# Building the per-block GNN weight matrices with column-tiled matmuls and on-chip DMA regrouping in place of PE transposes

A Trainium2 kernel in Tile, reviewed for correctness before it was run.

## The reference

~~~python
import numpy as np
import jax
import jax.numpy as jnp
def _softmax(x, axis=-1):
    return jax.nn.softmax(x, axis=axis)
def _gelu(x):
    return jax.nn.gelu(x, approximate=True)
def _silu(x):
    return jax.nn.silu(x)
def _sigmoid(x):
    return jax.nn.sigmoid(x)
def _layernorm(x, axis=-1, eps=1e-05):
    m = jnp.mean(x, axis=axis, keepdims=True)
    v = jnp.var(x, axis=axis, keepdims=True)
    return (x - m) / jnp.sqrt(v + eps)
def _scatter_add(tgt, idx, src, axis=0):
    return tgt.at[idx].add(src)
def _segment_sum(src, seg, n):
    return jax.ops.segment_sum(src, seg, n)
kernel_name = 'mk_gnn_ffn_d1_gnn_r8_b6500b'
def setup_inputs(seed: int=0):
    np.random.seed(seed)
    _w = jnp.asarray
    def _rec_inputs():
        import jax
        import jax.numpy as jnp
        _gk = jax.random.key(seed)
        x = -0.0002928 + 1 * jax.random.normal(jax.random.fold_in(_gk, 1), (2048, 256), jnp.float32)
        _s = jax.random.randint(jax.random.fold_in(_gk, 2), (32768,), 0, 2048, jnp.int32)
        _d = jax.random.randint(jax.random.fold_in(_gk, 3), (32768,), 0, 2048, jnp.int32)
        _loop = jnp.arange(2048, dtype=jnp.int32)
        src = jnp.concatenate([_s, _d, _loop])
        dst = jnp.concatenate([_d, _s, _loop])
        _o = jnp.argsort(dst, stable=True)
        src = src[_o]
        dst = dst[_o]
        edge_weight = 0.000469736 + 0.999927 * jax.random.normal(jax.random.fold_in(_gk, 12), (67584,), jnp.float32)
        node_vec1 = jax.random.uniform(jax.random.fold_in(_gk, 13), (2048, 1), jnp.float32, 0.0, 1)
        return (x, src, dst, edge_weight, node_vec1)
    x, src, dst, edge_weight, node_vec1 = _rec_inputs()
    def _L0_gnn_setup():
        import jax, jax.numpy as jnp
        import numpy as np
        IN_FEATURES = 2048
        OUT_FEATURES = 2048
        NNZ = 125000
        BATCH = 256
        key = jax.random.key(seed)
        k1, k2, k3 = jax.random.split(key, 3)
        x = jax.random.normal(k1, (IN_FEATURES, BATCH), dtype=jnp.float32)
        values = jax.random.normal(k2, (NNZ,), dtype=jnp.float32)
        indices = jax.random.randint(k3, (2, NNZ), 0, OUT_FEATURES, dtype=jnp.int64)
        bias = jnp.zeros((OUT_FEATURES, 1), dtype=jnp.float32)
        return {'x': x, 'values': values, 'indices': indices, 'bias': bias}
    _L0_gnn_all = _L0_gnn_setup()
    _L0_gnn_in = {k: v for k, v in _L0_gnn_all.items() if k in ()}
    del _L0_gnn_all
    def _L0_ffn_setup():
        import jax, jax.numpy as jnp
        import numpy as np
        TOP_K = 2
        LN_EPS = 1e-05
        key = jax.random.key(seed)
        ks = jax.random.split(key, 8)
        B, S, D, E, H = (16, 1024, 256, 8, 1024)
        x = jax.random.normal(ks[0], (B, S, D), dtype=jnp.float32)
        Wr = jax.random.normal(ks[1], (D, E), dtype=jnp.float32) * 0.1
        br = jnp.zeros((E,), dtype=jnp.float32)
        ln_g = jnp.ones((E, D), dtype=jnp.float32)
        ln_b = jnp.zeros((E, D), dtype=jnp.float32)
        W1 = jax.random.normal(ks[2], (E, D, H), dtype=jnp.float32) * (1.0 / np.sqrt(D))
        b1 = jnp.zeros((E, H), dtype=jnp.float32)
        W2 = jax.random.normal(ks[3], (E, H, D), dtype=jnp.float32) * (1.0 / np.sqrt(H))
        b2 = jnp.zeros((E, D), dtype=jnp.float32)
        return {'x': x, 'Wr': Wr, 'br': br, 'ln_g': ln_g, 'ln_b': ln_b, 'W1': W1, 'b1': b1, 'W2': W2, 'b2': b2}
    _L0_ffn_all = _L0_ffn_setup()
    _L0_ffn_in = {k: v for k, v in _L0_ffn_all.items() if k in ('Wr', 'br', 'ln_g', 'ln_b', 'W1', 'b1', 'W2', 'b2')}
    del _L0_ffn_all
    return {'x': x, 'src': src, 'dst': dst, 'edge_weight': edge_weight, 'node_vec1': node_vec1, 'L0_ffn_Wr': _L0_ffn_in['Wr'], 'L0_ffn_br': _L0_ffn_in['br'], 'L0_ffn_ln_g': _L0_ffn_in['ln_g'], 'L0_ffn_ln_b': _L0_ffn_in['ln_b'], 'L0_ffn_W1': _L0_ffn_in['W1'], 'L0_ffn_b1': _L0_ffn_in['b1'], 'L0_ffn_W2': _L0_ffn_in['W2'], 'L0_ffn_b2': _L0_ffn_in['b2']}
def reference(x, src, dst, edge_weight, node_vec1, L0_ffn_Wr, L0_ffn_br, L0_ffn_ln_g, L0_ffn_ln_b, L0_ffn_W1, L0_ffn_b1, L0_ffn_W2, L0_ffn_b2):
    import jax
    import jax.numpy as jnp
    def _L0_gnn_ref(x, values, indices, bias):
        import jax, jax.numpy as jnp
        import numpy as np
        IN_FEATURES = 2048
        OUT_FEATURES = 2048
        NNZ = 125000
        BATCH = 256
        row = indices[0]
        col = indices[1]
        gathered = values[:, None] * x[col]
        out = jax.ops.segment_sum(gathered, row, num_segments=OUT_FEATURES)
        return out + bias
    def _L0_ffn_ref(x, Wr, br, ln_g, ln_b, W1, b1, W2, b2):
        import jax, jax.numpy as jnp
        import numpy as np
        TOP_K = 2
        LN_EPS = 1e-05
        B, S, D = x.shape
        N = B * S
        xt = x.reshape(N, D)
        logits = xt @ Wr + br
        probs = jax.nn.softmax(logits, axis=-1)
        top_p, top_idx = jax.lax.top_k(probs, TOP_K)
        weights = top_p / top_p.sum(axis=-1, keepdims=True)
        mu = xt.mean(axis=-1, keepdims=True)
        var = ((xt - mu) ** 2).mean(axis=-1, keepdims=True)
        xn = (xt - mu) * jax.lax.rsqrt(var + LN_EPS)
        xe = xn[None, :, :] * ln_g[:, None, :] + ln_b[:, None, :]
        h = jax.nn.gelu(jnp.einsum('end,edh->enh', xe, W1) + b1[:, None, :], approximate=False)
        y = jnp.einsum('enh,ehd->end', h, W2) + b2[:, None, :]
        y_tok = jnp.transpose(y, (1, 0, 2))
        sel = jnp.take_along_axis(y_tok, top_idx[:, :, None], axis=1)
        out = (weights[:, :, None] * sel).sum(axis=1)
        return out.reshape(B, S, D)
    edge_index = jnp.stack([src, dst])
    x = x + _L0_gnn_ref(_layernorm(x, axis=-1), edge_weight, edge_index, node_vec1)
    x = x + _L0_ffn_ref(_layernorm(x, axis=-1)[None], L0_ffn_Wr, L0_ffn_br, L0_ffn_ln_g, L0_ffn_ln_b, L0_ffn_W1, L0_ffn_b1, L0_ffn_W2, L0_ffn_b2)[0]
    return x
~~~

## The kernel before

This version passed the check below.

~~~python
from contextlib import ExitStack
import concourse.bass as bass
import concourse.tile as tile
from concourse import mybir
from concourse._compat import with_exitstack
from concourse.bass import ds
from concourse.masks import make_identity
F32 = mybir.dt.float32
BF16 = mybir.dt.bfloat16
I32 = mybir.dt.int32
AF = mybir.ActivationFunctionType
OP = mybir.AluOpType
AX = mybir.AxisListType
PSUM = bass.MemoryType.PSUM
DRAM = bass.MemoryType.DRAM
WAITS = mybir.DependencyInfo(mybir.DependencyClass.Sync, mybir.DependencyReason.DATA)
P = 128
EPS = 1e-5
@with_exitstack
def kernel_body(
    ctx: ExitStack,
    tc: tile.TileContext,
    x: bass.AP,
    src: bass.AP,
    dst: bass.AP,
    edge_weight: bass.AP,
    node_vec1: bass.AP,
    Wr: bass.AP,
    br: bass.AP,
    ln_g: bass.AP,
    ln_b: bass.AP,
    W1: bass.AP,
    b1: bass.AP,
    W2: bass.AP,
    b2: bass.AP,
    out: bass.AP,
):
    nc = tc.nc
    N, D = x.shape
    NE, _, H = W1.shape
    E = src.shape[0]
    NB = N // P
    EJ = E // P
    KD = D // P
    KH = H // P
    GC = 2
    NG = N // GC
    GQ = NG // P
    RK = NB * GC
    GB = P // GC
    GH = GB // 2
    CB = 4
    TS = 256
    TT = TS // P
    NS = 2 * N // TS + NE - 1
    RW = D + 8
    AHEAD = 2
    consts = ctx.enter_context(tc.tile_pool(name="consts", bufs=1))
    small = ctx.enter_context(tc.tile_pool(name="small", bufs=2))
    dram = ctx.enter_context(tc.tile_pool(name="dram", bufs=1, space=DRAM))
    gnn = ctx.enter_context(ExitStack())
    xpool = gnn.enter_context(tc.tile_pool(name="xpool", bufs=1))
    first_i = xpool.tile([P, 1], I32, name="first_i")
    nc.sync.dma_start(first_i, dst.rearrange("(p j) -> p j", p=P)[:, 0:1])
    acc = consts.tile([P, NB, D], F32, name="acc")
    xv = x.rearrange("(b p) d -> p b d", p=P)
    xn_sb = xpool.tile([P, NB, D], F32, name="xn_sb")
    for q in range(4):
        s = slice(q * NB // 4, (q + 1) * NB // 4)
        (nc.sync, nc.scalar)[q % 2].dma_start(acc[:, s, :], xv[:, s, :])
    nv_rows = small.tile([NB, P], F32, name="nv_rows", bufs=1)
    nc.sync.dma_start(nv_rows, node_vec1.rearrange("(b p) o -> b (p o)", p=P))
    b1_rows = small.tile([NE * KH, P], F32, name="b1_rows", bufs=1)
    nc.sync.dma_start(b1_rows, b1.rearrange("e (c p) -> (e c) p", p=P))
    g_rows = small.tile([NE * KD, P], F32, name="g_rows", bufs=1)
    nc.sync.dma_start(g_rows, ln_g.rearrange("e (k p) -> (e k) p", p=P))
    be_rows = small.tile([NE * KD, P], F32, name="be_rows", bufs=1)
    nc.sync.dma_start(be_rows, ln_b.rearrange("e (k p) -> (e k) p", p=P))
    b2_sb = consts.tile([NE, D], F32, name="b2_sb")
    nc.scalar.dma_start(b2_sb, b2)
    wr_sb = consts.tile([P, KD, NE], F32, name="wr_sb")
    nc.scalar.dma_start(wr_sb, Wr.rearrange("(k p) e -> p k e", p=P))
    br_sb = consts.tile([P, NE], F32, name="br_sb")
    nc.scalar.dma_start(br_sb, bass.AP(tensor=br.tensor, offset=br.offset, ap=[[0, P], [1, NE]]))
    ident = consts.tile([P, P], F32, name="ident")
    make_identity(nc, ident)
    jp = consts.tile([P, P], I32, name="jp")
    nc.gpsimd.iota(jp, pattern=[[1, P]], base=0, channel_multiplier=-1)
    before = consts.tile([P, P], F32, name="before")
    nc.vector.tensor_scalar(before, jp, 0.0, None, op0=OP.is_gt)
    ones = consts.tile([P, P], F32, name="ones")
    nc.vector.memset(ones, 1.0)
    iota_p = consts.tile([P, P], F32, name="iota_p")
    nc.gpsimd.iota(iota_p, pattern=[[1, P]], base=0, channel_multiplier=0,
                   allow_small_or_imprecise_dtypes=True)
    eps_sb = consts.tile([P, 1], F32, name="eps_sb")
    nc.vector.memset(eps_sb, EPS)
    keep = consts.tile([P, NE, NB], F32, name="keep")
    nc.vector.memset(keep, 1.0)
    nc.vector.memset(keep[:, :, 0:1], 0.0)
    tok = consts.tile([P, NB], F32, name="tok")
    nc.gpsimd.iota(tok, pattern=[[P, NB]], base=0, channel_multiplier=1,
                   allow_small_or_imprecise_dtypes=True)
    spare_r = consts.tile([P, TT], F32, name="spare_r")
    nc.gpsimd.iota(spare_r, pattern=[[P, TT]], base=N, channel_multiplier=1,
                   allow_small_or_imprecise_dtypes=True)
    slot_e = consts.tile([P, NS], F32, name="slot_e")
    slot_i = consts.tile([1, NS + 1], I32, name="slot_i")
    xe_d = dram.tile([NS * TS, RW], F32, name="xe_d")
    y_d = dram.tile([N + TS, D], F32, name="y_d")
    cols_d = dram.tile([NE, P, KH + 2 * KD], F32, name="cols_d")
    none = consts.tile([P, RW], F32, name="none")
    nc.vector.memset(none, 0.0)
    nc.vector.memset(none[:, D:D + 2], -1.0)
    fv = xe_d.rearrange("(p r) c -> p r c", p=P)
    nr = NS * TS // P
    iota_b = consts.tile([P, P], BF16, name="iota_b")
    nc.vector.tensor_copy(iota_b, iota_p)
    col0 = consts.tile([P, GQ], F32, name="col0")
    nc.gpsimd.iota(col0, pattern=[[GC * P, GQ]], base=0, channel_multiplier=GC,
                   allow_small_or_imprecise_dtypes=True)
    gid = consts.tile([P, GQ], F32, name="gid")
    nc.vector.tensor_scalar(gid, col0, 1.0 / GC, None, op0=OP.mult)
    win = gnn.enter_context(tc.tile_pool(name="win", bufs=1))
    valid = win.tile([P, GQ, P], F32, name="valid")
    one_d = lambda t: t.rearrange("(e o) -> e o", o=1)
    wins = [None] * GQ
    runs = [None] * GQ
    find = gnn.enter_context(tc.tile_pool(name="find", bufs=1))
    blk = find.tile([P, GQ], F32, name="blk")
    blk_i = find.tile([P, GQ], I32, name="blk_i")
    at = find.tile([P, GQ], F32, name="at")
    at_i = find.tile([P, GQ], I32, name="at_i")
    def find_blocks(pf, q0, q1):
        less = find.tile([P, GQ, P], F32, name="less")
        l = less[:, q0:q1, :]
        nc.vector.tensor_tensor(l, pf[:, None, :].to_broadcast([P, q1 - q0, P]),
                                col0[:, q0:q1, None].to_broadcast([P, q1 - q0, P]), OP.is_lt)
        nc.vector.tensor_reduce(blk[:, q0:q1], l, AX.X, OP.add)
        nc.vector.tensor_scalar(blk[:, q0:q1], blk[:, q0:q1], -1.0, 0.0, op0=OP.add, op1=OP.max)
        nc.vector.tensor_copy(blk_i[:, q0:q1], blk[:, q0:q1])
    def get_run(q):
        runs[q] = find.tile([P, EJ], I32, name="run", bufs=4)
        nc.gpsimd.indirect_dma_start(
            out=runs[q],
            out_offset=None,
            in_=dst.rearrange("(p j) -> p j", p=P),
            in_offset=bass.IndirectOffsetOnAxis(ap=blk_i[:, q:q + 1], axis=0),
        )
    def get_win(q):
        low = find.tile([P, EJ], F32, name="low")
        a = at[:, q:q + 1]
        nc.vector.tensor_scalar(low, runs[q], col0[:, q:q + 1], 0.0, op0=OP.is_lt, op1=OP.add,
                                accum_out=a)
        nc.vector.scalar_tensor_tensor(a, blk[:, q:q + 1], float(EJ), a, op0=OP.mult, op1=OP.add)
        nc.vector.tensor_scalar(at_i[:, q:q + 1], a, float(E - P), None, op0=OP.min)
        wins[q] = []
        for name, t, dt in (("s", src, I32), ("d", dst, I32), ("w", edge_weight, F32)):
            w = win.tile([P, P], dt, name=f"win_{name}{q}")
            nc.gpsimd.indirect_dma_start(
                out=w,
                out_offset=None,
                in_=one_d(t),
                in_offset=bass.IndirectOffsetOnAxis(ap=at_i[:, q:q + 1], axis=0),
            )
            wins[q].append(w)
    def new_stats(name):
        return (small.tile([P, NB, 6], F32, name="bn"), small.tile([P, NB, 2], F32, name=name))
    def block_stats(bn, mv, t, blocks):
        for b in blocks:
            nc.vector.bn_stats(bn[:, b, :], t[:, b, :])
            nc.vector.bn_aggr(mv[:, b, :], bn[:, b, :])
    def root(mv, name):
        sd = small.tile([P, NB], F32, name="sd")
        nc.scalar.activation(sd, mv[:, :, 1], AF.Sqrt, bias=eps_sb, scale=1.0)
        rs = small.tile([P, NB], F32, name=name + "r")
        nc.vector.reciprocal(rs, sd)
        return rs
    def stats(t, name):
        bn, mv = new_stats(name)
        block_stats(bn, mv, t, range(NB))
        return mv, root(mv, name)
    def normed(o, t, mv, rs, b):
        nc.vector.tensor_scalar(o, t, mv[:, b, 0:1], rs[:, b:b + 1],
                                op0=OP.subtract, op1=OP.mult)
    with ExitStack() as st:
        pool = lambda name, bufs, **k: st.enter_context(tc.tile_pool(name=name, bufs=bufs, **k))
        prep = pool("prep", 2)
        keys = pool("keys", 3)
        hotl = pool("hotl", 3)
        hotr = pool("hotr", 2)
        rowsp = pool("rowsp", 2)
        colsp = pool("colsp", CB + 2)
        ps_k = pool("ps_k", 1, space=PSUM)
        ps_a = pool("ps_a", 2, space=PSUM)
        ps_t = pool("ps_t", 1, space=PSUM)
        ps_s = pool("ps_s", 2, space=PSUM)
        two = lambda t, g, n: t[:, g * GH:(g + 1) * GH, None, :].to_broadcast([P, GH, n // 2, 2])
        pair = lambda n: iota_b[:, None, :n].rearrange("p o (n t) -> p o n t", t=2) \
                                            .to_broadcast([P, GH, n // 2, 2])
        fetched = []
        def make_keys(q):
            s_i, d_i, w_i = wins[q]
            g_i = prep.tile([P, P], I32, name="g_i")
            nc.vector.tensor_scalar(g_i, d_i, 1, None, op0=OP.arith_shift_right)
            nc.vector.tensor_scalar(valid[:, q, :], g_i, gid[:, q:q + 1], None, op0=OP.is_equal)
            b_i = prep.tile([P, P], I32, name="b_i")
            nc.vector.tensor_scalar(b_i, s_i, 7, None, op0=OP.arith_shift_right)
            f = prep.tile([P, 3, P], F32, name="f")
            st = nc.vector.scalar_tensor_tensor(f[:, 0, :], b_i, -float(P), s_i, op0=OP.mult,
                                           op1=OP.add)
            fetched.append(st.ins.name)
            cl = prep.tile([P, P], F32, name="cl")
            nc.vector.tensor_scalar(cl, d_i, col0[:, q:q + 1], None, op0=OP.subtract)
            nc.vector.scalar_tensor_tensor(f[:, 1, :], b_i, float(GC), cl, op0=OP.mult, op1=OP.add)
            nc.vector.tensor_mul(f[:, 2, :], w_i, valid[:, q, :])
            pk = ps_k.tile([P, 3, P], F32, name="pk")
            for i in range(3):
                nc.tensor.transpose(pk[:, i, :], f[:, i, :], ident)
            k2 = keys.tile([P, 2, P, 2], BF16, name="k2")
            for i in range(2):
                nc.scalar.copy(k2[:, i], pk[:, i, :, None].to_broadcast([P, P, 2]))
            w2 = keys.tile([P, 3, P, 2], BF16, name="w2")
            rest = pk[:, 2, :]
            for i in range(3):
                nc.scalar.copy(w2[:, i], rest[:, :, None].to_broadcast([P, P, 2]))
                if i < 2:
                    r = prep.tile([P, P], F32, name=f"r{i}")
                    nc.vector.tensor_tensor(r, rest, w2[:, i, :, 0], OP.subtract)
                    rest = r
            return k2, w2
        def make_rows(cb, k2, w2):
            ar = rowsp.tile([P, NB, P], F32, name="ar")
            ar_v = ar.rearrange("p b (g c) -> p b g c", c=GC)
            for h in range(2):
                g = cb % GC * 2 + h
                hl = hotl.tile([P, GH, P], BF16, name="hl")
                nc.vector.tensor_tensor(hl.rearrange("p g (n t) -> p g n t", t=2),
                                        two(k2[:, 0], g, P), pair(P), OP.is_equal)
                eq = hotr.tile([P, GH, RK], BF16, name="eq")
                eq_v = eq.rearrange("p g (n t) -> p g n t", t=2)
                nc.vector.tensor_tensor(eq_v, two(k2[:, 1], g, RK), pair(RK), OP.is_equal)
                hr = hotr.tile([P, 3, GH, RK], BF16, name="hr")
                for i in range(3):
                    st = nc.vector.tensor_tensor(hr[:, i].rearrange("p g (n t) -> p g n t", t=2),
                                                 eq_v, two(w2[:, i], g, RK), OP.mult)
                hots.append(st.ins)
                pa = ps_a.tile([P, GH, RK], F32, name="pa")
                for j in range(GH):
                    for i in range(3):
                        nc.tensor.matmul(pa[:, j, :], hl[:, j, :], hr[:, i, j, :],
                                         start=(i == 0), stop=(i == 2))
                nc.scalar.copy(ar_v[:, :, h * GH:(h + 1) * GH, :],
                               pa.rearrange("p g (b c) -> p b g c", c=GC))
            return ar
        def make_cols(ar):
            ac = colsp.tile([P, NB, P], F32, name="ac")
            for b in range(0, NB, 4):
                pt = ps_t.tile([P, 4, P], F32, name="pt")
                for i in range(4):
                    nc.tensor.transpose(pt[:, i, :], ar[:, b + i, :], ident)
                nc.scalar.copy(ac[:, b:b + 4, :], pt)
            return ac
        def add_blocks(cb, acs):
            for b in range(0, NB, 2):
                pa = ps_s.tile([P, 2, D], F32, name="py1")
                for i in range(2):
                    for c, ac in enumerate(acs):
                        nc.tensor.matmul(pa[:, i, :], ac[:, b + i, :], xn_sb[:, cb + c, :],
                                         start=(c == 0), stop=(c == len(acs) - 1))
                if cb:
                    nc.vector.tensor_add(acc[:, b:b + 2, :], acc[:, b:b + 2, :], pa)
                else:
                    for i in range(2):
                        nc.vector.scalar_tensor_tensor(
                            acc[:, b + i, :], acc[:, b + i, :], nv_c[:, b + i:b + i + 1],
                            pa[:, i, :], op0=OP.add, op1=OP.add)
        hots = []
        rows_of, cols_of = {}, {}
        with tc.manual_schedule(engines={mybir.EngineType.DVE, mybir.EngineType.Pool,
                                         mybir.EngineType.PE}):
            first = find.tile([P, 1], F32, name="first")
            nc.vector.tensor_copy(first, first_i)
            diag = find.tile([P, P], F32, name="diag")
            nc.vector.tensor_scalar(diag, ident, first, None, op0=OP.mult)
            pf = ps_s.tile([P, 2, D], F32, name="py1")[:, 0, :P]
            nc.tensor.matmul(pf, ones, diag, start=True, stop=True)
            find_blocks(pf, 0, 1)
            get_run(0)
            find_blocks(pf, 1, GQ)
            get_run(1)
            bn, mv = new_stats("mvx")
            block_stats(bn, mv, acc, range(0, 4))
            get_win(0)
            block_stats(bn, mv, acc, range(4, 8))
            get_win(1)
            get_run(2)
            get_run(3)
            block_stats(bn, mv, acc, range(8, 10))
            kept = [make_keys(0)]
            rows_of[0] = make_rows(0, *kept[0])
            kept.append(make_keys(1))
            block_stats(bn, mv, acc, range(10, NB))
            rs = root(mv, "mvx")
            shift = small.tile([P, NB], F32, name="shift", bufs=1)
            nc.vector.scalar_tensor_tensor(shift, mv[:, :, 0], -1.0, rs, op0=OP.mult, op1=OP.mult)
        with tc.issue_after(hots[0]):
            tr = ps_k.tile([P, 3, P], F32, name="pk").rearrange("p a b -> p (a b)")
            nt = NE * KH + 2 * NE * KD + NB
            cols = consts.tile([P, nt], F32, name="cols")
            o = 0
            for rows in (b1_rows, g_rows, be_rows, nv_rows):
                n = rows.shape[0]
                nc.tensor.transpose(tr[:, o:o + n], rows, ident[:n, :n])
                o += n
            nc.scalar.copy(cols, tr[:, :nt])
            nv_c = cols[:, NE * (KH + 2 * KD):]
            by_e = consts.tile([P, NE, KH + 2 * KD], F32, name="by_e")
            o = 0
            for lo, n in ((0, KH), (KH, KD), (KH + KD, KD)):
                nc.vector.tensor_copy(by_e[:, :, lo:lo + n],
                                      cols[:, o:o + NE * n].rearrange("p (e n) -> p e n", n=n))
                o += NE * n
        filled = []
        for cb in range(NB + 2):
            if 0 < cb < NB:
                rows_of[cb] = make_rows(cb, *kept[cb // GC])
            q = cb // GC + 1
            if cb % GC == 0 and 2 <= q + 1 < GQ:
                with tc.issue_after(hots[-1]):
                    get_win(q + 1)
                    if q + 3 < GQ:
                        get_run(q + 3)
            if cb % GC == 1 and q + 1 < GQ:
                with tc.issue_after(hots[-1]):
                    kept.append(make_keys(q + 1))
            if cb == 0:
                for b in range(NB):
                    nc.scalar.activation(xn_sb[:, b, :], acc[:, b, :], AF.Identity,
                                         bias=shift[:, b:b + 1], scale=rs[:, b:b + 1])
            if cb == NB - 2:
                for o, i in ((fv, none[:, None, :].to_broadcast([P, nr, RW])),
                             (cols_d.rearrange("e p c -> p e c"), by_e)):
                    ld = nc.sync.dma_start(o, i)
                    tc.add_manual_dep(ld.ins, fetched[-1], WAITS, reason="the edges first")
                    filled.append(ld)
            if cb >= 2 and cb % CB == 1:
                add_blocks(cb - 1 - CB, [cols_of.pop(c) for c in range(cb - 1 - CB, cb - 1)])
            if cb >= 1 and cb - 1 < NB:
                cols_of[cb - 1] = make_cols(rows_of.pop(cb - 1))
    used = small.tile([P, 1], F32, name="used", bufs=1)
    nc.vector.tensor_reduce(used, valid, AX.XY, OP.add)
    used_i = small.tile([1, 1], I32, name="used_i", bufs=1)
    with tc.tile_pool(name="ps_used", bufs=1, space=PSUM) as ps_used:
        pu = ps_used.tile([P, 1], F32, name="pu")
        nc.tensor.matmul(pu, ones, used, start=True, stop=True)
        nc.vector.tensor_copy(used_i, pu[0:1, :])
    _, (n_used,) = nc.values_load_multi_w_load_instructions(
        used_i, min_val=0, max_val=E,
        skip_runtime_bounds_check_because="a count of edges",
    )
    xn_d = dram.tile([N, D], F32, name="xn_d")
    off = small.tile([P, NB], F32, name="off", bufs=1)
    nc.gpsimd.iota(off, pattern=[[-P, NB]], base=0, channel_multiplier=0,
                   allow_small_or_imprecise_dtypes=True)
    with tc.If(n_used < E):
        nc.sync.dma_start(xn_d.rearrange("(b p) d -> p b d", p=P), xn_sb)
        nc.sync.dma_start(acc, xv)
        for b in range(NB):
            nc.vector.tensor_scalar(acc[:, b, :], acc[:, b, :], nv_c[:, b:b + 1], None, op0=OP.add)
        by_tile = lambda t: t.rearrange("(t p o) -> t p o", p=P, o=1)
        with tc.tile_pool(name="any", bufs=2) as anyp, tc.tile_pool(
            name="ps_any", bufs=2, space=PSUM
        ) as ps_any, tc.For_i(0, E // P, 1) as t:
            cells = []
            for name, a, dt in (("s_t", src, I32), ("d_t", dst, I32), ("w_t", edge_weight, F32)):
                cell = anyp.tile([P, 1], dt, name=name)
                nc.sync.dma_start(cell, by_tile(a)[ds(t, 1)].rearrange("t p o -> (t p) o"))
                cells.append(cell)
            s_t, d_t, w_t = cells
            g = anyp.tile([P, D], F32, name="g")
            nc.gpsimd.indirect_dma_start(
                out=g,
                out_offset=None,
                in_=xn_d[:, :],
                in_offset=bass.IndirectOffsetOnAxis(ap=d_t, axis=0),
            )
            s_f = anyp.tile([P, 1], F32, name="s_f")
            nc.vector.tensor_copy(s_f, s_t)
            s_b = anyp.tile([P, NB], F32, name="s_b")
            nc.vector.tensor_scalar(s_b, off, s_f, None, op0=OP.add)
            for b in range(NB):
                hot = anyp.tile([P, P], F32, name="hot")
                nc.vector.tensor_scalar(hot, iota_p, s_b[:, b:b + 1], w_t, op0=OP.is_equal,
                                        op1=OP.mult)
                ps = ps_any.tile([P, D], F32, name="ps")
                nc.tensor.matmul(ps, hot, g, start=True, stop=True)
                nc.vector.tensor_add(acc[:, b, :], acc[:, b, :], ps)
    gnn.close()
    with tc.tile_pool(name="route", bufs=1) as route, tc.tile_pool(
        name="xtT", bufs=3
    ) as xtTp, tc.tile_pool(name="ps_tr", bufs=3, space=PSUM) as ps_tr, tc.tile_pool(
        name="ps_lg", bufs=1, space=PSUM
    ) as ps_lg, tc.tile_pool(name="ps_b2", bufs=2, space=PSUM) as ps_b2:
        xt = route.tile([P, NB, D], F32, name="xt")
        xrow = route.tile([P, NB, RW], F32, name="xrow")
        nc.vector.tensor_copy(xrow[:, :, D + 4:D + 5], tok[:, :, None])
        nc.vector.memset(xrow[:, :, D + 5:], 0.0)
        nc.sync.dma_start(y_d[N:, :].rearrange("(t p) d -> p t d", p=P),
                          none[:, None, :D].to_broadcast([P, TT, D]))
        mv, rs = stats(acc, "mva")
        for b in range(NB):
            normed(xt[:, b, :], acc[:, b, :], mv, rs, b)
        lg = ps_lg.tile([P, NB, NE], F32, name="lg")
        for b in range(NB):
            pt = ps_tr.tile([P, KD, P], F32, name="pt")
            for k in range(KD):
                nc.tensor.transpose(pt[:, k, :], xt[:, b, k * P:(k + 1) * P], ident)
            xtT = xtTp.tile([P, KD, P], F32, name="xtT")
            nc.scalar.copy(xtT, pt)
            for k in range(KD):
                nc.tensor.matmul(lg[:, b, :], xtT[:, k, :], wr_sb[:, k, :],
                                 start=(k == 0), stop=(k == KD - 1))
        mv, rs = stats(xt, "mvt")
        for b in range(NB):
            normed(xrow[:, b, :D], xt[:, b, :], mv, rs, b)
        full = [P, NB, NE]
        io = iota_p[:, None, :NE].to_broadcast(full)
        z = route.tile(full, F32, name="z")
        nc.vector.tensor_add(z, lg, br_sb[:, None, :].to_broadcast(full))
        top = route.tile([P, 2, NB], F32, name="top")
        nc.vector.tensor_reduce(top[:, 0, :], z, AX.X, OP.max)
        nc.vector.tensor_sub(z, z, top[:, 0, :, None].to_broadcast(full))
        ex = route.tile(full, F32, name="ex")
        nc.scalar.activation(ex, z, AF.Exp)
        left = route.tile(full, F32, name="left")
        nc.vector.tensor_copy(left, ex)
        hits = []
        for i in range(2):
            nc.vector.tensor_reduce(top[:, i, :], left, AX.X, OP.max)
            other = route.tile(full, F32, name=f"other{i}")
            nc.vector.tensor_tensor(other, left, top[:, i, :, None].to_broadcast(full),
                                    OP.is_lt)
            nc.vector.scalar_tensor_tensor(other, other, float(NE), io, op0=OP.mult, op1=OP.add)
            first = xrow[:, :, D + i]
            nc.vector.tensor_reduce(first, other, AX.X, OP.min)
            hit = route.tile(full, F32, name=f"hit{i}")
            nc.vector.tensor_tensor(hit, io, xrow[:, :, D + i:D + i + 1].to_broadcast(full),
                                    OP.is_equal)
            hits.append(hit)
            if i == 0:
                nc.vector.scalar_tensor_tensor(left, hit, -2.0, left, op0=OP.mult, op1=OP.add)
        sel = route.tile(full, F32, name="sel")
        nc.vector.tensor_add(sel, hits[0], hits[1])
        pc = ps_lg.tile([P, 2, NB * NE], F32, name="pc")
        sel_f = sel.rearrange("p b e -> p (b e)")
        nc.tensor.matmul(pc[:, 0, :], before, sel_f, start=True, stop=True)
        nc.tensor.matmul(pc[:, 1, :], ones, sel_f, start=True, stop=True)
        tot = route.tile([P, NE, NB], F32, name="tot_e")
        nc.vector.tensor_copy(tot, pc[:, 1, :].rearrange("p (b e) -> p e b", e=NE))
        run = route.tile([P, NE, NB], F32, name="run")
        nc.vector.tensor_tensor_scan(run.rearrange("p e b -> p (e b)"),
                                     keep.rearrange("p e b -> p (e b)"),
                                     tot.rearrange("p e b -> p (e b)"), 0.0,
                                     op0=OP.mult, op1=OP.add)
        ns_i = route.tile([P, NE], I32, name="ns_i")
        nc.vector.tensor_scalar(ns_i, run[:, :, NB - 1], float(TS - 1), None, op0=OP.add)
        nc.vector.tensor_scalar(ns_i, ns_i, TS.bit_length() - 1, None, op0=OP.arith_shift_right)
        ns = route.tile([P, NE], F32, name="ns")
        nc.vector.tensor_copy(ns, ns_i)
        upto_e = route.tile([P, NE], F32, name="upto_e")
        nc.vector.tensor_tensor_scan(upto_e, ones[:, :NE], ns, 0.0, op0=OP.mult, op1=OP.add)
        nc.vector.tensor_sub(run, run, tot)
        from_e = route.tile([P, NE], F32, name="from_e")
        nc.vector.tensor_sub(from_e, upto_e, ns)
        nc.vector.tensor_scalar(from_e, from_e, float(TS), None, op0=OP.mult)
        nc.vector.tensor_add(run, run, from_e[:, :, None].to_broadcast([P, NE, NB]))
        row = route.tile(full, F32, name="row")
        nc.vector.tensor_tensor(row, pc[:, 0, :].rearrange("p (b e) -> p b e", e=NE),
                                run.rearrange("p e b -> p b e"), OP.add)
        rows = route.tile([P, 2, NB], F32, name="rows")
        for i in range(2):
            nc.vector.tensor_mul(hits[i], hits[i], row)
            nc.vector.tensor_reduce(rows[:, i, :], hits[i], AX.X, OP.add)
        rows_i = route.tile([P, 2, NB], I32, name="rows_i")
        nc.vector.tensor_copy(rows_i, rows)
        both = route.tile([P, NB], F32, name="both")
        nc.vector.tensor_add(both, top[:, 0, :], top[:, 1, :])
        share = route.tile([P, NB], F32, name="share")
        nc.vector.reciprocal(share, both)
        for i in range(2):
            nc.vector.tensor_mul(xrow[:, :, D + 2 + i], top[:, i, :], share)
        sent = []
        for b in range(NB):
            for i in range(2):
                st = nc.gpsimd.indirect_dma_start(
                    out=xe_d[:, :],
                    out_offset=bass.IndirectOffsetOnAxis(ap=rows_i[:, i, b:b + 1], axis=0),
                    in_=xrow[:, b, :],
                    in_offset=None,
                )
                tc.declare_no_dep(st.ins, group="sent", reason="rows are unique")
                tc.add_to_no_dep_group("sent", st.ins)
                for f in filled:
                    tc.add_manual_dep(st.ins, f.ins.name, WAITS, reason="empty rows first")
                sent.append(st.ins.name)
        nc.vector.tensor_scalar(slot_e, iota_p[:, :NS], upto_e[:, 0:1], None, op0=OP.is_ge)
        for e in range(1, NE - 1):
            nc.vector.scalar_tensor_tensor(slot_e, iota_p[:, :NS], upto_e[:, e:e + 1], slot_e,
                                           op0=OP.is_ge, op1=OP.add)
        nc.vector.tensor_copy(slot_i[:, :NS], slot_e[0:1, :])
        nc.vector.tensor_copy(slot_i[:, NS:NS + 1], upto_e[0:1, NE - 1:NE])
        nc.vector.tensor_mul(ex, ex, sel)
        wgt = route.tile(full, F32, name="wgt")
        nc.vector.tensor_mul(wgt, ex, share[:, :, None].to_broadcast(full))
        wgtT = route.tile([NE, NB, P], F32, name="wgtT")
        for q in range(NB // 4):
            pt = ps_tr.tile([P, 4, P], F32, name="pt")
            for i in range(4):
                nc.tensor.transpose(pt[:NE, i, :], wgt[:, 4 * q + i, :], ident)
            nc.scalar.copy(wgtT[:, 4 * q:4 * q + 4, :], pt[:NE])
        for b in range(NB):
            pb = ps_b2.tile([P, D], F32, name="pb")
            nc.tensor.matmul(pb, wgtT[:, b, :], b2_sb, start=True, stop=True)
            nc.vector.tensor_add(acc[:, b, :], acc[:, b, :], pb)
            if b % 4 == 3:
                nc.scalar.dma_start(
                    y_d[:N, :].rearrange("(b p) d -> p b d", p=P)[:, b - 3:b + 1, :],
                    acc[:, b - 3:b + 1, :])
    with tc.tile_pool(name="wpool", bufs=1) as wpool, tc.tile_pool(
        name="slot", bufs=2
    ) as slotp, tc.tile_pool(name="ps_x", bufs=1, space=PSUM) as ps_x, tc.tile_pool(
        name="ps_h", bufs=4, space=PSUM
    ) as ps_h, tc.tile_pool(name="ps_y", bufs=2, space=PSUM) as ps_y:
        _, offs = nc.values_load_multi_w_load_instructions(
            slot_i[0:1, :NS], engines=[mybir.EngineType.SP], min_val=0, max_val=NE - 1,
            skip_runtime_bounds_check_because="a count of at most NE - 1 ends",
        )
        _, (n_slots,) = nc.values_load_multi_w_load_instructions(
            slot_i[0:1, NS:NS + 1], min_val=N * 2 // TS, max_val=NS,
            skip_runtime_bounds_check_because="the sum of the experts' slots",
        )
        xe_v = xe_d.rearrange("(s t p) c -> s p t c", t=TT, p=P)
        sets = []
        for i in range(AHEAD + 1):
            sets.append((
                wpool.tile([P, TT, RW], F32, name=f"xs{i}"),
                wpool.tile([P, KD, H], F32, name=f"w1_{i}"),
                wpool.tile([P, KH, D], F32, name=f"w2_{i}"),
                wpool.tile([P, KH + 2 * KD], F32, name=f"ec{i}"),
            ))
        heads = []
        for i in range(2):
            heads.append((
                wpool.tile([P, KD, TS], F32, name=f"xeT{i}"),
                wpool.tile([P, TT], F32, name=f"wt{i}"),
                wpool.tile([P, TT], I32, name=f"to_i{i}"),
            ))
        def load_slot(s):
            if s >= NS:
                return
            e = ds(offs[s], 1)
            xs, w1, w2, ec = sets[s % len(sets)]
            nc.sync.dma_start(w1, W1[e].rearrange("o (k p) h -> p (o k) h", p=P))
            nc.sync.dma_start(ec, cols_d[e].rearrange("o p c -> p (o c)"))
            if s == 0:
                load_rows(s, xs)
            nc.sync.dma_start(w2, W2[e].rearrange("o (c p) d -> p (o c) d", p=P))
            if s:
                load_rows(s, xs)
        def load_rows(s, xs):
            ld = nc.sync.dma_start(xs, xe_v[s])
            for name in sent:
                tc.add_manual_dep(ld.ins, name, WAITS, reason="reads what it wrote")
        def head(s):
            if s >= NS:
                return
            xs, w1, w2, ec = sets[s % len(sets)]
            xeT, wt, to_i = heads[s % 2]
            pt = ps_x.tile([P, KD, TS], F32, name="px")
            for t in range(TT):
                for k in range(KD):
                    nc.tensor.transpose(pt[:, k, t * P:(t + 1) * P],
                                        xs[:, t, k * P:(k + 1) * P], ident)
            for k in range(KD):
                nc.vector.tensor_scalar(xeT[:, k, :], pt[:, k, :], ec[:, KH + k:KH + k + 1],
                                        ec[:, KH + KD + k:KH + KD + k + 1],
                                        op0=OP.mult, op1=OP.add)
            mine = slotp.tile([P, TT, 2], F32, name="mine")
            nc.vector.tensor_scalar(mine, xs[:, :, D:D + 2], slot_e[:, s:s + 1], None,
                                    op0=OP.is_equal)
            wr = slotp.tile([P, TT, 2], F32, name="wr")
            nc.vector.tensor_mul(wr, mine, xs[:, :, D + 2:D + 4])
            nc.vector.tensor_reduce(wt, wr, AX.X, OP.add)
            any_ = slotp.tile([P, TT], F32, name="any")
            nc.vector.tensor_reduce(any_, mine, AX.X, OP.add)
            to = slotp.tile([P, TT], F32, name="to")
            nc.vector.tensor_sub(to, xs[:, :, D + 4], spare_r)
            nc.vector.tensor_mul(to, to, any_)
            nc.vector.tensor_add(to_i, to, spare_r)
        def run_slot(s):
            xs, w1, w2, ec = sets[s % len(sets)]
            xeT, wt, to_i = heads[s % 2]
            hT = slotp.tile([P, KH, TS], F32, name="hT")
            for c in range(KH):
                ph = ps_h.tile([P, TS], F32, name="ph")
                for k in range(KD):
                    nc.tensor.matmul(ph, w1[:, k, c * P:(c + 1) * P], xeT[:, k, :],
                                     start=(k == 0), stop=(k == KD - 1))
                nc.scalar.activation(hT[:, c, :], ph, AF.Gelu, bias=ec[:, c:c + 1], scale=1.0)
            head(s + 1)
            for t in range(TT):
                py = ps_y.tile([P, D], F32, name="py")
                for c in range(KH):
                    nc.tensor.matmul(py, hT[:, c, t * P:(t + 1) * P], w2[:, c, :],
                                     start=(c == 0), stop=(c == KH - 1))
                ys = slotp.tile([P, D], F32, name="ys")
                nc.vector.tensor_scalar(ys, py, wt[:, t:t + 1], None, op0=OP.mult)
                st = nc.gpsimd.indirect_dma_start(
                    out=y_d[:, :],
                    out_offset=bass.IndirectOffsetOnAxis(ap=to_i[:, t:t + 1], axis=0),
                    in_=ys,
                    in_offset=None,
                    compute_op=OP.add,
                )
                tc.declare_no_dep(st.ins, group=f"slot{s}", reason="rows are unique in a slot")
                tc.add_to_no_dep_group(f"slot{s}", st.ins)
        SURE = N * 2 // TS
        for s in range(AHEAD):
            load_slot(s)
        head(0)
        for s in range(SURE):
            load_slot(s + AHEAD)
            run_slot(s)
        with ExitStack() as nest:
            for s in range(SURE, NS):
                nest.enter_context(tc.If(n_slots > s))
                load_slot(s + AHEAD)
                run_slot(s)
    for q in range(4):
        s = slice(q * N // 4, (q + 1) * N // 4)
        (nc.sync, nc.scalar)[q % 2].dma_start(out[s, :], y_d[s, :])
_INS = ["x", "src", "dst", "edge_weight", "node_vec1", "L0_ffn_Wr", "L0_ffn_br", "L0_ffn_ln_g",
        "L0_ffn_ln_b", "L0_ffn_W1", "L0_ffn_b1", "L0_ffn_W2", "L0_ffn_b2"]
def kernel(**inputs):
    import numpy as np
    import concourse.bacc as bacc
    from concourse.bass_utils import run_bass_kernel_spmd
    nc = bacc.Bacc("TRN2", target_bir_lowering=False, num_devices=1)
    arrays, args = {}, []
    for name in _INS:
        a = np.ascontiguousarray(inputs[name])
        arrays[f"in_{name}"] = a
        args.append(nc.dram_tensor(f"in_{name}", a.shape, mybir.dt.from_np(a.dtype),
                                   kind="ExternalInput").ap())
    args.append(nc.dram_tensor("out_0", (2048, 256), F32, kind="ExternalOutput").ap())
    with tile.TileContext(nc) as tc:
        kernel_body(tc, *args)
    r = run_bass_kernel_spmd(nc, [arrays], core_ids=[0])
    return r.results[0]["out_0"]
~~~

## The change

The change swaps the matmul operands in `make_rows`, so that the 32 (destination, source-block) keys of a group land on PSUM partitions and the 128 source offsets lie along the free dimension. Four groups share the PE array through `tile_position=(0, j * RK)`, one per 32-column strip. The key becomes `cl * NB + b`, which makes each destination's 16 source blocks contiguous partitions. Sixteen SBUF-to-SBUF DMAs per block then place the rows in the layout `add_blocks` reads. This drops `make_cols`, its PE transposes, its PSUM pool and its ScalarE copies.

~~~diff
--- before.py
+++ after.py
@@ -48,8 +48,9 @@
     GQ = NG // P
     RK = NB * GC
     GB = P // GC
     GH = GB // 2
+    QP = P // RK
     CB = 4
     TS = 256
     TT = TS // P
     NS = 2 * N // TS + NE - 1
@@ -188,13 +189,12 @@
         prep = pool("prep", 2)
         keys = pool("keys", 3)
         hotl = pool("hotl", 3)
         hotr = pool("hotr", 2)
-        rowsp = pool("rowsp", 2)
+        rowsp = pool("rowsp", 3)
         colsp = pool("colsp", CB + 2)
         ps_k = pool("ps_k", 1, space=PSUM)
         ps_a = pool("ps_a", 2, space=PSUM)
-        ps_t = pool("ps_t", 1, space=PSUM)
         ps_s = pool("ps_s", 2, space=PSUM)
         two = lambda t, g, n: t[:, g * GH:(g + 1) * GH, None, :].to_broadcast([P, GH, n // 2, 2])
         pair = lambda n: iota_b[:, None, :n].rearrange("p o (n t) -> p o n t", t=2) \
                                             .to_broadcast([P, GH, n // 2, 2])
@@ -211,9 +211,9 @@
                                            op1=OP.add)
             fetched.append(st.ins.name)
             cl = prep.tile([P, P], F32, name="cl")
             nc.vector.tensor_scalar(cl, d_i, col0[:, q:q + 1], None, op0=OP.subtract)
-            nc.vector.scalar_tensor_tensor(f[:, 1, :], b_i, float(GC), cl, op0=OP.mult, op1=OP.add)
+            nc.vector.scalar_tensor_tensor(f[:, 1, :], cl, float(NB), b_i, op0=OP.mult, op1=OP.add)
             nc.vector.tensor_mul(f[:, 2, :], w_i, valid[:, q, :])
             pk = ps_k.tile([P, 3, P], F32, name="pk")
             for i in range(3):
                 nc.tensor.transpose(pk[:, i, :], f[:, i, :], ident)
@@ -229,10 +229,10 @@
                     nc.vector.tensor_tensor(r, rest, w2[:, i, :, 0], OP.subtract)
                     rest = r
             return k2, w2
         def make_rows(cb, k2, w2):
-            ar = rowsp.tile([P, NB, P], F32, name="ar")
-            ar_v = ar.rearrange("p b (g c) -> p b g c", c=GC)
+            ac = colsp.tile([P, NB, P], F32, name="ac")
+            ac_v = ac.rearrange("(h j m c) b r -> h j c b m r", h=2, j=QP, c=GC)
             for h in range(2):
                 g = cb % GC * 2 + h
                 hl = hotl.tile([P, GH, P], BF16, name="hl")
                 nc.vector.tensor_tensor(hl.rearrange("p g (n t) -> p g n t", t=2),
@@ -244,23 +244,23 @@
                 for i in range(3):
                     st = nc.vector.tensor_tensor(hr[:, i].rearrange("p g (n t) -> p g n t", t=2),
                                                  eq_v, two(w2[:, i], g, RK), OP.mult)
                 hots.append(st.ins)
-                pa = ps_a.tile([P, GH, RK], F32, name="pa")
-                for j in range(GH):
+                pa = ps_a.tile([P, GH // QP, P], F32, name="pa")
+                for m in range(GH // QP):
                     for i in range(3):
-                        nc.tensor.matmul(pa[:, j, :], hl[:, j, :], hr[:, i, j, :],
-                                         start=(i == 0), stop=(i == 2))
-                nc.scalar.copy(ar_v[:, :, h * GH:(h + 1) * GH, :],
-                               pa.rearrange("p g (b c) -> p b g c", c=GC))
-            return ar
-        def make_cols(ar):
-            ac = colsp.tile([P, NB, P], F32, name="ac")
-            for b in range(0, NB, 4):
-                pt = ps_t.tile([P, 4, P], F32, name="pt")
-                for i in range(4):
-                    nc.tensor.transpose(pt[:, i, :], ar[:, b + i, :], ident)
-                nc.scalar.copy(ac[:, b:b + 4, :], pt)
+                        for j in range(QP):
+                            nc.tensor.matmul(pa[j * RK:(j + 1) * RK, m, :],
+                                             hr[:, i, j * GH // QP + m, :],
+                                             hl[:, j * GH // QP + m, :],
+                                             start=(i == 0), stop=(i == 2),
+                                             tile_position=(0, j * RK))
+                ar = rowsp.tile([P, GH // QP, P], F32, name="ar")
+                nc.scalar.copy(ar, pa)
+                for j in range(QP):
+                    for c in range(GC):
+                        o = j * RK + c * NB
+                        nc.sync.dma_start(ac_v[h, j, c], ar[o:o + NB])
             return ac
         def add_blocks(cb, acs):
             for b in range(0, NB, 2):
                 pa = ps_s.tile([P, 2, D], F32, name="py1")
@@ -275,9 +275,9 @@
                         nc.vector.scalar_tensor_tensor(
                             acc[:, b + i, :], acc[:, b + i, :], nv_c[:, b + i:b + i + 1],
                             pa[:, i, :], op0=OP.add, op1=OP.add)
         hots = []
-        rows_of, cols_of = {}, {}
+        cols_of = {}
         with tc.manual_schedule(engines={mybir.EngineType.DVE, mybir.EngineType.Pool,
                                          mybir.EngineType.PE}):
             first = find.tile([P, 1], F32, name="first")
             nc.vector.tensor_copy(first, first_i)
@@ -297,9 +297,9 @@
             get_run(2)
             get_run(3)
             block_stats(bn, mv, acc, range(8, 10))
             kept = [make_keys(0)]
-            rows_of[0] = make_rows(0, *kept[0])
+            cols_of[0] = make_rows(0, *kept[0])
             kept.append(make_keys(1))
             block_stats(bn, mv, acc, range(10, NB))
             rs = root(mv, "mvx")
             shift = small.tile([P, NB], F32, name="shift", bufs=1)
@@ -323,9 +323,9 @@
                 o += NE * n
         filled = []
         for cb in range(NB + 2):
             if 0 < cb < NB:
-                rows_of[cb] = make_rows(cb, *kept[cb // GC])
+                cols_of[cb] = make_rows(cb, *kept[cb // GC])
             q = cb // GC + 1
             if cb % GC == 0 and 2 <= q + 1 < GQ:
                 with tc.issue_after(hots[-1]):
                     get_win(q + 1)
@@ -345,10 +345,8 @@
                     tc.add_manual_dep(ld.ins, fetched[-1], WAITS, reason="the edges first")
                     filled.append(ld)
             if cb >= 2 and cb % CB == 1:
                 add_blocks(cb - 1 - CB, [cols_of.pop(c) for c in range(cb - 1 - CB, cb - 1)])
-            if cb >= 1 and cb - 1 < NB:
-                cols_of[cb - 1] = make_cols(rows_of.pop(cb - 1))
     used = small.tile([P, 1], F32, name="used", bufs=1)
     nc.vector.tensor_reduce(used, valid, AX.XY, OP.add)
     used_i = small.tile([1, 1], I32, name="used_i", bufs=1)
     with tc.tile_pool(name="ps_used", bufs=1, space=PSUM) as ps_used:
~~~

## The check

The check is the build for the chip, then a run in the instruction-level simulator with its race detector on. The run must end, and the outputs must be finite and agree with the reference within bounds. The ways it can end:

A. it passes
B. a data race: two accesses to the same memory (SBUF, PSUM or DRAM) that nothing orders, a PSUM bank conflict among them
C. a semaphore race: a wait that different increments can meet, or an increment or clear that is not ordered with a wait and can change what the wait sees
D. deadlock or hang: instructions wait on each other for ever, whether the build finds the cycle, the simulator stops, or the run times out
E. NaN or inf turns up in an output or on the way
F. wrong values: finite, but they differ from the reference by more than the check allows
G. a read of memory that was never written or still holds another tile's data, or an access out of bounds
H. the build refuses the kernel: no space, an operand or instruction that the hardware rules do not allow, or a check of the builder such as low-precision accumulation
I. the chip stops the program with an error

## The review, before the run

The sizes are NB=16, GC=2, RK=32, GH=32 and QP=4, so `GH // QP` is 8.

**Index algebra: safe.** The matmul gives `pa[32j + 16c + b, m, n]` for group `8j + m` of half `h`. That group's destination within the block is `64h + 16j + 2m + c`. The split `"(h j m c) b r"` with m=8 gives the same partition. The 2·4·2 DMAs of 8 rows each cover all 128 partitions of `ac`. The new key `cl*16 + b` matches `o = j * RK + c * NB`. An edge outside the group has weight zero through `valid`.

**PSUM space and banks: safe.** `pa` is 8·128·4 = 4096 bytes, two banks as before. Each matmul output is 512 bytes inside one bank. The total is ps_k 1 + ps_a 4 + ps_s 2 = 7 banks.

**Accumulation flags: safe.** The four `j` groups are interleaved within each `i`, but each owns one 32-partition quadrant. The Trainium skill, "PSUM — Partial Sum Buffer", says that a start clears only the bank and quadrants it writes. Within a quadrant, `m` finishes all three `i` before the next start. Every element is written before `nc.scalar.copy(ar, pa)`.

**Tile position: probably safe.** K=128 and M=32 with output partitions 0/32/64/96 match `(0, 32j)`.

**Slots: safe.** `ac` is now first written one trip earlier. At cb=5 blocks 0..5 are live, six tiles against `CB + 2` = 6. `add_blocks` frees 0..3 before block 6 needs a slot, and cb=9 and cb=13 repeat this. `ar` is 4 KiB with three slots. Its ScalarE writer and DMA readers are tracked as ordinary tile accesses.

**Leftover references: safe.** `rows_of`, `make_cols` and `ps_t` are gone together, and `hots` is still appended once per half.

**Numerics: safe.** The three-way bf16 split and the fp32 accumulation are unchanged, and the DMA copies fp32 exactly.

**Least trusted: `nc.sync.dma_start(ac_v[h, j, c], ar[o:o + NB])`.** A row of `ac` is 16·128 = 2048 elements. The destination view, in the order `b m r`, has pattern `[[128, 16], [4096, 8], [1, 128]]`. Dim 0 steps 128 elements, a sixteenth of a row, so it stays inside one partition. The partition step of two rows sits in dim 1.

The source is well formed: `[[1024, 16], [128, 8], [1, 128]]`, with partitions leading. The copy therefore exchanges a partition dimension with a free one in a single DMA. Reordering dims cannot help: putting `m` first on the destination moves the source's partition dim `b` to second place.

The Trainium skill, "DMA: Bandwidth & Descriptors", says that the partition of an SBUF-side pattern comes from dim 0 only, and that later steps run on inside that partition's row. It also says that the compiler rejects the plain transposed form, which this resembles, since dim 0 is not a whole number of rows.

Every SBUF-side DMA in the old kernel has the partition dimension first. This is the first that does not.

Three results are possible:
- A build that enforces the hardware rule refuses the operand.
- A simulator that models the chip sends each block's rows along the wrong partition. Most of `ac` then stays unwritten, and `add_blocks` reads NaN or another tile's bytes.
- A simulator that indexes flatly as `partition * row + element` gets exactly the intended layout, and everything passes.

No line of the kernel closes this suspicion. Among the legal forms are one DMA per destination partition and a bounce through DRAM. Dependency tracking over this odd pattern is a smaller risk of a missed wait before `add_blocks`.

Chances: A 0.29, B 0.04, C 0.01, D 0.02, E 0.04, F 0.08, G 0.11, H 0.40, I 0.01.

Forecast: H

## The result

The version was refused by the build.

~~~text
ValueError: I-384: neuron-cc cannot compile the DMA traced at kernel.py:262. Its destination access pattern on ac_276 is [[128, 16], [4096, 8], [1, 128]] ([step, count] in elements, after Bass reshaped it to match the other side), starting at element 0. Dim 0 has a step of 128, but dim 0 on SB visits partitions, which are 2048 elements apart in this tensor. To stay inside one partition, make that partition dim 0 with a count of 1 and put the steps in later dims, for example tile[p : p + 1, :].rearrange("o (a b) -> o a b", b=...). To visit several partitions, step a multiple of 2048 elements, or issue one DMA for each step of dim 0.
  line 657, in kernel: r = run_bass_kernel_spmd(nc, [arrays], core_ids=[0])
~~~

## The repair

A later version passed the same check. Against the failing version:

~~~diff
--- before.py
+++ after.py
@@ -230,8 +230,8 @@
                     rest = r
             return k2, w2
         def make_rows(cb, k2, w2):
-            ac = colsp.tile([P, NB, P], F32, name="ac")
-            ac_v = ac.rearrange("(h j m c) b r -> h j c b m r", h=2, j=QP, c=GC)
+            ad = dram.tile([P, NB, P], F32, name="ad", bufs=CB)
+            ad_v = ad.rearrange("(m j) b r -> (j b) m r", m=GB // QP)
             for h in range(2):
                 g = cb % GC * 2 + h
                 hl = hotl.tile([P, GH, P], BF16, name="hl")
@@ -250,16 +250,14 @@
                     for i in range(3):
                         for j in range(QP):
                             nc.tensor.matmul(pa[j * RK:(j + 1) * RK, m, :],
-                                             hr[:, i, j * GH // QP + m, :],
-                                             hl[:, j * GH // QP + m, :],
+                                             hr[:, i, m * QP + j, :], hl[:, m * QP + j, :],
                                              start=(i == 0), stop=(i == 2),
                                              tile_position=(0, j * RK))
                 ar = rowsp.tile([P, GH // QP, P], F32, name="ar")
                 nc.scalar.copy(ar, pa)
-                for j in range(QP):
-                    for c in range(GC):
-                        o = j * RK + c * NB
-                        nc.sync.dma_start(ac_v[h, j, c], ar[o:o + NB])
+                nc.sync.dma_start(ad_v[:, h * GH // QP:(h + 1) * GH // QP, :], ar)
+            ac = colsp.tile([P, NB, P], F32, name="ac")
+            nc.sync.dma_start(ac, ad)
             return ac
         def add_blocks(cb, acs):
             for b in range(0, NB, 2):
~~~

## Which parts matter

Each of these was run through the same check:

- only the part of the repair at lines 253 to 254 (from `hr[:, i, j * GH // QP + m, :],`) of the failing version: was refused by the build, as before
- the repair without its part at lines 253 to 254 (from `hr[:, i, j * GH // QP + m, :],`) of the failing version: gave wrong values ("output 0 (2048, 256): relative error 1.344e+00 (under 2e-2 is asked for); farthest at (559, 74): 27.247283935546875 for -19.75600814819336")

## Why

The fault is one line of `make_rows`: `nc.sync.dma_start(ac_v[h, j, c], ar[o:o + NB])`. Its destination view comes from `ac.rearrange("(h j m c) b r -> h j c b m r", h=2, j=QP, c=GC)`.

`ac` is `[P, NB, P]` = `[128, 16, 128]`, so one partition's row is 16·128 = 2048 elements. In the split partition index `(h j m c)`, `c` steps one row and `m` steps GC = 2 rows, which is 4096 elements with a count of 8. The dim `b` lies inside a row and steps 128 elements with a count of 16.

Indexing away `h`, `j` and `c` leaves `b m r`: `[[128, 16], [4096, 8], [1, 128]]`, starting at element 0 for h = j = c = 0. That is the pattern printed in the message. Dim 0 should step whole rows of 2048 but steps 128, and the real partition movement sits in dim 1.

The source, `ar[o:o + NB]`, has 16 partitions first and then `m` and `r` inside the partition. The two sides disagree about which dim is the partition. The source spreads `b` over partitions and `m` along them, while the destination does the reverse. The order `b m r` makes the shapes agree, so the copy is sound as a flat array assignment, but SBUF addressing cannot express it. The build refuses it before any simulation.

The cure is the DRAM tile together with the store and the load that replace the sixteen DMAs. `ad = dram.tile([P, NB, P], F32, name="ad", bufs=CB)` takes the regrouping, because a DRAM tile has no partition dim to respect. The store `nc.sync.dma_start(ad_v[:, h * GH // QP:(h + 1) * GH // QP, :], ar)` has all 128 partitions of `ar` first on its SBUF side. The load `nc.sync.dma_start(ac, ad)` is partition-first on `ac`. No SBUF pattern now exchanges a partition dim with a free one, so this removes the fault and does not merely silence the check. Sixteen DMAs per block become three; no timing is shown.

The lines `hr[:, i, m * QP + j, :], hl[:, m * QP + j, :],` do not touch the refused operand. Applied alone they were refused as before. They are still needed with the new layout.

`ad_v` splits rows as `(m j)` with m = 16, so its `j` has 8 values, which stand for 2·j + c of the matmul loop. The PSUM partition 32j + 16c + b is 16·(2j + c) + b, which matches `(j b)`. The row written is 8·(8h + m) + 2j + c. The destination held there must be the same number, so the group inside the half must be 4m + j, which is `m * QP + j`.

With the old `j * GH // QP + m` the destination would be 64h + 16j + 2m + c, so results are stored under other destinations' rows. The run without these lines gave exactly such a finite failure: relative error 1.344e+00.

The regrouping also makes the store one simple pattern. `j` steps 2048 and `b` steps 128 sixteen times, so `(j b)` is a single run of 128 steps of 128 elements.

The passing repair keeps the new key, `tile_position=(0, j * RK)`, the two-bank `pa` and the earlier allocation of `ac`, so none of these is at fault. The evidence does not settle what the simulator would have computed from the refused pattern, nor whether an SBUF-to-SBUF form with one DMA per destination partition builds (not run).

## On a chip

The build stops this kernel, so it never reaches a chip. The DMA page of the Trainium skill says that the hardware takes the partition from dim 0 only and runs later steps along that partition's row, so a step of 4096 elements would leave the 2048-element row of `ac` and hit unrelated bytes. What a chip would do with dim 0's step of 128 elements is not shown.

## The review in hindsight

The review was right and named the exact line. The deciding step was writing the view out as numbers, "`[[128, 16], [4096, 8], [1, 128]]`", and comparing dim 0 with the row: "Dim 0 steps 128 elements, a sixteenth of a row, so it stays inside one partition." The tool printed the same pattern and the same objection.

It also showed that reordering the dims would only move the problem to the source side, and it named a bounce through DRAM as a legal form, which is what the repair does. The PSUM banks, start flags, slots and new key that it called safe, and the tile position that it called probably safe, are kept by the passing version, which changes the group order and the row split to suit its own layout.

It left three outcomes open and gave H 0.40, because the rule it relied on speaks both of patterns that build and mis-address and of a form the compiler rejects. The code alone does not decide between those, so the hedge was fair.

## What to carry to other kernels

When a change replaces a transpose or a regrouping with SBUF-to-SBUF DMAs, write out [step, count] for both sides. On an SBUF side, dim 0 must step whole rows of the tensor, or have a count of 1, and matching shapes prove nothing. Check too that the later dims stay inside one row, since the hardware runs them along the same partition. If a dim is a partition on one side and a free dim on the other, a DRAM tile between two partition-first DMAs is a form that passed here. When the intermediate layout changes, rederive the loop index that fills it, since here the repair without its new index built and gave wrong values.
